# A change to a kernel

A Trainium2 kernel in raw Bass. Each change is traced through the code before it is run; then its result is given, and at the end why.

## The inputs

From the reference program:

~~~python
kernel_name = 'mk_decoder_preln_d4_seqx_r8_1fc3be'
~~~

The reference program's inputs, by name, type and shape:

~~~text
x: float32 [4, 256, 256]
ctx_1024: float32 [4, 256, 128]
fside_BxS2xS2_0: float32 [4, 256, 256]
fside_BxSx2_0: float32 [4, 256, 2]
L0_attn_norm_w: float32 [256]
L0_attn_in_proj_w: float32 [6448, 256]
L0_attn_conv_w: float32 [3072, 4]
L0_attn_conv_b: float32 [3072]
L0_attn_dt_bias: float32 [48]
L0_attn_A_log: float32 [48]
L0_attn_D_param: float32 [48]
L0_attn_inner_norm_w: float32 [3072]
L0_attn_out_proj_w: float32 [256, 3072]
L0_attn_conv_state: float32 [1, 3072, 3]
L0_attn_ssm_state: float32 [1, 48, 128, 64]
L0_xattn_Wq: float32 [128, 128]
L0_xattn_bq: float32 [128]
L0_xattn_Wk: float32 [128, 128]
L0_xattn_bk: float32 [128]
L0_ffn_gate_w: float32 [256, 64]
L0_ffn_gate_proj: float32 [64, 256, 96]
L0_ffn_up_proj: float32 [64, 256, 96]
L0_ffn_down_proj: float32 [64, 96, 256]
L1_attn_Wq: float32 [256, 256]
L1_attn_bq: float32 [256]
L1_attn_Wk: float32 [256, 256]
L1_attn_bk: float32 [256]
L1_attn_Wv: float32 [256, 256]
L1_attn_bv: float32 [256]
L1_attn_Wo: float32 [256, 256]
L1_attn_bo: float32 [256]
L1_xattn_in_proj_w: float32 [256, 128]
L1_xattn_conv_w: float32 [256, 4]
L1_xattn_conv_b: float32 [256]
L1_xattn_x_proj_w: float32 [40, 256]
L1_xattn_dt_proj_w: float32 [256, 8]
L1_xattn_dt_proj_b: float32 [256]
L1_xattn_A_log: float32 [256, 16]
L1_xattn_D: float32 [256]
L1_ffn_weight: float32 [256, 256]
L1_ffn_bias: float32 [256]
L2_attn_Wq: float32 [256, 256]
L2_attn_Wk: float32 [64, 256]
L2_attn_Wv: float32 [64, 256]
L2_attn_Wo: float32 [256, 256]
L2_ffn_w_r: float32 [256]
L2_ffn_b_r: float32 []
L2_ffn_w1: float32 [256, 1024]
L2_ffn_b1: float32 [1024]
L2_ffn_w2: float32 [1024, 256]
L2_ffn_b2: float32 [256]
L3_attn_W_in: float32 [8224, 256]
L3_attn_W_out: float32 [256, 2048]
L3_attn_gamma: float32 [2048]
L3_attn_beta: float32 [2048]
L3_attn_D: float32 [32, 64]
L3_xattn_Wq: float32 [256, 256]
L3_xattn_Wkv: float32 [128, 512]
L3_xattn_Wout: float32 [256, 256]
L3_xattn_bout: float32 [256]
L3_ffn_wg: float32 [256, 8]
L3_ffn_w1: float32 [8, 128, 256]
L3_ffn_w2: float32 [8, 256, 128]
~~~

## The kernel

This version passes the check below. Parts that the changes do not touch are left out, as marked.

~~~python
from contextlib import ExitStack
import numpy as np
import concourse.bass as bass
from concourse import mybir
F32 = mybir.dt.float32
BF16 = mybir.dt.bfloat16
ALU = mybir.AluOpType
ACT = mybir.ActivationFunctionType
AX = mybir.AxisListType.X
P = 128
B = 4
S = 256
# ... lines 13 to 16 left out
CTX = 128
# ... lines 18 to 22 left out
WARM_UP = 56
SEM_BASE = 110
SEM_EARLY, SEM_LATE = 250, 251
class Stage:
# ... lines 27 to 30 left out
    def sem(self, *names):
        new = [self.nc.alloc_semaphore(f"{self.name}_{n}", num=SEM_BASE + len(self.sems) + i)
               for i, n in enumerate(names)]
        self.sems += new
        return new if len(new) > 1 else new[0]
    def sbuf(self, name, shape, dtype=F32):
        return self.stack.enter_context(self.nc.sbuf_tensor(f"{self.name}_{name}", shape, dtype))
    def psum(self, name, shape, dtype=F32):
# ... lines 39 to 48 left out
def in_order(engine, sem):
    count = [0]
    def link(instruction):
        count[0] += 1
        instruction.then_inc(sem, 1)
        engine.wait_ge(sem, count[0])
        return instruction
    return link
def newton_rsqrt(nc, link, y, v, t):
    link(nc.vector.tensor_tensor(t, y, y, ALU.mult))
# ... lines 59 to 65 stand in the diff
        mv = st.sbuf("mv", [P, NT, 2])
        var = st.sbuf("var", [P, NT])
        logv = st.sbuf("logv", [P, NT])
# ... lines 69 to 71 left out
        v_chain, var_ready, a_chain, rstd_ready, xn_ready, transposed, copied, added = st.sem(
            "v_chain", "var_ready", "a_chain", "rstd_ready", "xn_ready", "transposed", "copied", "added")
        loaded, w_in = st.sem("loaded", "w_in")
        if rms:
            norm_w = st.sbuf("norm_w", [P, KT])
        with st.block() as block:
            @block.sync
            def _(sp):
                if rms:
                    sp.dma_start(norm_w[:, :], g["in"]["norm_w"]).then_inc(loaded, 16)
                for to, of in loads:
                    sp.dma_start(to, of).then_inc(w_in, 16)
                if loads:
                    sp.wait_ge(w_in, 16 * len(loads))
                if early:
                    sp.wait_ge(*early)
            @block.vector
            def _(dve):
                link = in_order(dve, v_chain)
                def factors(src, turn, eps, raw):
# ... lines 92 to 103 left out
                    dve.wait_ge(rstd_ready, turn)
                    newton_rsqrt(nc, link, rstd[:, :], var[:, :], tmp[:, :])
                factors(res, 1, LN_EPS, False)
                for t in range(NT):
                    nc.vector.tensor_scalar(xn[:, t, :], res[:, t, :], mv[:, t, 0:1], rstd[:, t:t + 1],
                                            ALU.subtract, ALU.mult).then_inc(xn_ready, 1)
# ... lines 110 to 116 left out
                for b in range(B):
                    dve.wait_ge(transposed, b + 1)
                    if rms:
# ... lines 120 to 123 left out
                    elif b % 2 == 0:
                        nc.vector.tensor_copy(xT[:, :, b, :], pt[:, b, :, :])
            @block.scalar
# ... lines 127 to 132 stand in the diff
                    nc.scalar.activation(rstd[:, :], logv[:, :], ACT.Exp, scale=-0.5).then_inc(rstd_ready, 1)
                if not rms:
                    for b in range(1, B, 2):
                        act.wait_ge(transposed, b + 1)
                        nc.scalar.copy(xT[:, :, b, :], pt[:, b, :, :])
            @block.gpsimd
            def _(pool):
                if rms:
# ... lines 141 to 144 left out
            def _(pe):
                for b in range(B):
                    pe.wait_ge(xn_ready, NT * rms + ST * (b + 1))
# ... lines 148 to 151 left out
                    last.then_inc(transposed, 1)
L0_H, L0_HD, L0_N, L0_CONV = 48, 64, 128, 4
# ... lines 154 to 160 stand in the diff
        w_in = wst.sbuf("w_in", [P, KT, 2 * L0_I + 2 * L0_N + L0_H])
        w_out = wst.sbuf("w_out", [P, L0_J, D])
# ... lines 163 to 194 stand in the diff
        for kind, there in (("unit", has(n - 2)), ("element", p_pe(n))):
            if there:
# ... lines 197 to 203 stand in the diff
        sg = st.sbuf("sg", [P, 2, S])
        xf = st.sbuf("xf", [P, RX, S])
        xtok = st.sbuf("xtok", [P, 2, ST, P])
        dec = st.sbuf("dec", [P, 2, 2, SC])
        ec = st.sbuf("ec", [P, 2, S])
        gg = st.sbuf("gg", [P, 2, SC])
# ... lines 210 to 214 left out
        m3 = st.sbuf("m3", [P, 2, SC])
        cT = st.sbuf("cT", [P, 2, S])
        cs = st.sbuf("cs", [L0_H, 6, S], BF16)
        bnd = st.sbuf("bnd", [P, L0_J, 3])
        btmp = st.sbuf("btmp", [P, L0_J, 2])
        neg_a = st.sbuf("neg_a", [L0_H, 1])
        small = st.sbuf("small", [P, 5, ST])
        dt, bT, hc = xn[0:L0_H, 0:6, :], xn[:, 6, :], xn[:, 7, :]
        px = st.psum("px", [P, 512])
        pz = st.psum("pz", [P, 512])
        pt = st.psum("pt", [P, 512])
        pd = st.psum("pd", [P, 2, 512])
# ... lines 227 to 234 stand in the diff
            "x_proj", "ident_done", "edge_done", "tap_done", "th_done", "xf_done", "pt_written", "pt_read", "pd_done",
            "ph_done", "dec_done", "ec_done", "gg_done", "hc_done", "xd_done", "py_done", "y_done", "sq_done",
            "sum_done", "z_done", "thz_done", "sz_done", "yg_done", "out_done", "sg_done")
        (dt_act, dt_dve, split_done, ms_done, log_done, guess, v_chain, res_done) = st.sem(
            "dt_act", "dt_dve", "split_done", "ms_done", "log_done", "guess", "v_chain", "res_done")
        EDGE = 7
        with st.block() as block:
# ... lines 242 to 253 stand in the diff
                    for q in range(L0_G):
                        for i in range(3):
                            at = 32 * q + i
# ... lines 257 to 262 stand in the diff
            @block.tensor
            def _(pe):
# ... lines 265 to 267 left out
                def project(out, c0, w, b):
                    for k in range(KT):
                        last = nc.tensor.matmul(out, w_in[:, k, c0:c0 + w], xT[:, k, b, :],
# ... lines 271 to 278 stand in the diff
                        project(px[:, 0:S], XC + n % L0_J * P, P, n // L0_J).then_inc(x_proj, 1)
                    u = n - 2
                    if has(u):
                        b, j = divmod(u, L0_J)
                        pt_free(pt_at["unit", n])
# ... lines 284 to 288 left out
                        if j == 0:
                            pe.wait_ge(rows, 16 * NROWS * (b + 1))
                        if u >= 1:
                            pe.wait_ge(dec_done, u)
                            pe.wait_ge(ec_done, u)
# ... lines 294 to 303 stand in the diff
                                         start=True, stop=True).then_inc(ph_done, 1)
                    u = n - 3
                    if has(u):
                        b, j = divmod(u, L0_J)
                        pe.wait_ge(gg_done, u + 1)
# ... lines 309 to 323 left out
                    if has(u):
                        b, j = divmod(u, L0_J)
                        pe.wait_ge(yg_done, u + 1)
                        if u == 0:
                            pe.wait_ge(w_out_in, 16)
                        if j == 0 and b >= 1:
                            pe.wait_ge(res_done, ST * b)
                        for t in range(ST):
                            last = nc.tensor.matmul(po[:, t * D:(t + 1) * D], yg[:, u % RY, t * P:(t + 1) * P],
                                                    w_out[:, j, :], start=(j == 0 and t == 0),
                                                    stop=(j == L0_J - 1 and t == ST - 1))
# ... lines 335 to 352 stand in the diff
                    if b is not None and k == 4:
                        pe.wait_ge(sum_done, (b + 1) * (L0_J - 1))
                        for t in range(ST):
                            last = nc.tensor.matmul(pt[:, S + t:S + t + 1], ssum[:, b % 2, t * P:(t + 1) * P],
                                                    g["ones"][:, 0:1], start=(t == 0), stop=(t == ST - 1))
                        last.then_inc(pt_written, 1)
            @block.scalar
            def _(act):
                nc.scalar.activation(neg_a[:, :], heads[:, 1:2], ACT.Exp).then_inc(neg_exp, 1)
                for n in range(FIRST, END):
# ... lines 363 to 368 left out
                    if has(n):
                        if n == 0:
                            act.wait_ge(pool_chain, EDGE)
# ... lines 372 to 384 left out
                    if has(u):
                        act.wait_ge(pt_written, pt_at["unit", n] + 1)
# ... lines 387 to 390 left out
                        act.wait_ge(pd_done, u + 1)
                        if u >= 2:
                            act.wait_ge(gg_done, u - 1)
                            act.wait_ge(hc_done, u - 1)
                        nc.scalar.activation(dec[:, u % 2, :, :], pd[:, :, 0:SC], ACT.Exp).then_inc(dec_done, 1)
                        act.wait_ge(ph_done, u + 1)
                        nc.scalar.activation(ec[:, u % 2, :], ph[:, 0:S], ACT.Exp).then_inc(ec_done, 1)
                    u = n - 4
                    if has(u):
# ... lines 400 to 405 left out
                        else:
                            into = sq[:, u % 2, :]
                            if j >= 3:
                                act.wait_ge(sum_done, b * (L0_J - 1) + j - 2)
                            elif b >= 1:
                                act.wait_ge(sum_done, b * (L0_J - 1))
                        nc.scalar.activation(into, xf[:, u % RX, :], ACT.Square).then_inc(sq_done, 1)
                    u = n - 3
                    if has(u):
                        act.wait_ge(z_done, u + 1)
                        if u >= 2:
                            act.wait_ge(sz_done, u - 1)
# ... lines 418 to 452 stand in the diff
                            nc.scalar.activation(dt[:, 3, :], dt[:, 2, :], ACT.Ln, bias=1.0).then_inc(dt_act, 1)
                        if bn is not None:
                            act.wait_ge(ms_done, bn + 1)
                            nc.scalar.activation(small[:, 2, :], small[:, 1, :], ACT.Ln).then_inc(log_done, 1)
                            act.wait_ge(log_done, bn + 1)
                            nc.scalar.activation(small[:, 3, :], small[:, 2, :], ACT.Exp,
                                                 scale=-0.5).then_inc(guess, 1)
                        if n < U:
                            nc.scalar.preload_act_table_set(EXP_TANH)
            @block.gpsimd
            def _(pool):
                link = in_order(pool, pool_chain)
                link(nc.gpsimd.tensor_scalar(chan[:, :, 0:5], chan[:, :, 0:5], 0.5, None, ALU.mult))
                link(nc.gpsimd.tensor_scalar(chan[:, :, 6:7], chan[:, :, 6:7], 0.5, None, ALU.mult))
                link(nc.gpsimd.tensor_tensor(bnd[:, :, :], chan[:, :, 7:10],
                                             chan[:, :, 0:1].broadcast_to([P, L0_J, 3]), ALU.mult))
                link(nc.gpsimd.tensor_tensor(btmp[:, :, 0:2], chan[:, :, 8:10],
                                             chan[:, :, 1:2].broadcast_to([P, L0_J, 2]), ALU.mult))
# ... lines 471 to 478 stand in the diff
                        nc.gpsimd.tensor_tensor(acc[:, n % RA, 0:3], acc[:, n % RA, 0:3], bnd[:, n % L0_J, :],
                                                ALU.add).then_inc(edge_done, 1)
# ... lines 481 to 489 left out
                    if has(u):
                        b, j = divmod(u, L0_J)
                        if j >= 1:
                            pool.wait_ge(sq_done, u + 1)
                            if j >= 2:
                                pool.wait_ge(sum_done, b * (L0_J - 1) + j - 1)
                            nc.gpsimd.tensor_tensor(ssum[:, b % 2, :], ssum[:, b % 2, :], sq[:, u % 2, :],
                                                    ALU.add).then_inc(sum_done, 1)
            @block.vector
# ... lines 499 to 513 stand in the diff
                    b, k = norm_step(n)
                    if b is not None and k == 7:
                        dve.wait_ge(guess, b + 1)
                        newton_rsqrt(nc, link, small[:, 3, :], small[:, 1, :], small[:, 4, :])
                        dve.wait_ge(out_done, (b + 1) * L0_J)
# ... lines 519 to 523 left out
                    if has(v):
                        bv, jv = divmod(v, L0_J)
                        dve.wait_ge(ec_done, v + 1)
                        if v >= 1:
                            dve.wait_ge(xd_done, v)
# ... lines 529 to 539 stand in the diff
                    w = n - 4
                    if has(w):
                        dve.wait_ge(thz_done, w + 1)
# ... lines 543 to 549 left out
                    if has(v):
                        dve.wait_ge(hc_done, v + 1)
                        dve.wait_ge(xf_done, v + 1)
                        dve.wait_ge(pt_written, pt_at["unit", v + 2] + 1)
# ... lines 554 to 567 left out
                    if has(v):
                        dve.wait_ge(xd_done, v + 1)
                        dve.wait_ge(py_done, v + 1)
                        nc.vector.tensor_tensor(xf[:, v % RX, :], xf[:, v % RX, :], py[:, 0:S],
                                                ALU.add).then_inc(y_done, 1)
                    b, k = norm_step(n)
                    if b is not None and k == 5:
# ... lines 575 to 610 stand in the diff
def res4(res):
    return res[:, :, :].rearrange("p (b t) d -> p b t d", b=B)
def warm_up(nc, out, identb, maskT, n=WARM_UP):
    for _ in range(n):
        nc.tensor.matmul(out, identb[:, :], maskT[:, :], start=True, stop=True)
def split_rows(nc, link, c, r1, r2, parts, done):
    link(nc.vector.tensor_copy(parts[0], c))
    link(nc.vector.tensor_tensor(r1, c, parts[0], ALU.subtract))
# ... lines 619 to 624 left out
def row3(rows, h, groups, n=3):
    at = 32 * (h % groups)
    return rows[at:at + n, h // groups, :]
def log_decays(nc, outs, rowsL, rowsR, heads, groups, identb, maskT, last_rows=()):
    pairs = [(out, row3(rowsL, h, groups, 6), row3(rowsR, h, groups, 6)) for out, h in zip(outs, heads)]
    for out, left, right in pairs:
        nc.tensor.matmul(out[:, 0:S], left[:, 0:P], right, start=True, stop=False)
    for out, left, right in pairs:
        nc.tensor.matmul(out[:, S:S + P], left[:, P:S], right[:, P:S], start=False, stop=False)
    for out, lhs, rhs in last_rows:
        nc.tensor.matmul(out, lhs, rhs, start=True, stop=True)
    for out, left, right in pairs:
        last = nc.tensor.matmul(out.rearrange("p (n c) -> p n c", c=P)[:, 0:3:2, :], identb[:, :],
                                maskT[:, None, :].broadcast_to([P, 2, P]), start=False, stop=True)
    return last
def context_mix(nc, g):
    res, xT, I = g["res"], g["xT"], g["in"]
    with Stage(nc, "l0xw") as wst:
# ... lines 643 to 645 left out
        with Stage(nc, "l0x") as st:
# ... lines 647 to 654 left out
            proj, qk_done, energy, max_done, att_done, v_chain, scaled, transp, attT_done, mixed, added = st.sem(
                "proj", "qk_done", "energy", "max_done", "att_done", "v_chain", "scaled", "transp", "attT_done",
                "mixed", "added")
            with st.block() as block:
# ... lines 659 to 694 left out
                def _(act):
                    for b in range(B + 1):
# ... lines 697 to 704 left out
                        if b >= 1:
# ... lines 706 to 708 left out
                            nc.scalar.copy(attT[:, (b - 1) % 2, :, :], pT[:, (b - 1) % 2, :, :]).then_inc(attT_done, 1)
# ... lines 710 to 734 left out
MOE_E, MOE_K, MOE_F, MOE_UNROLL, MOE_RING = 64, 8, 96, 32, 6
MOE_BIG = 2.0 ** 63
def mixture(nc, g):
    res, xT, I = g["res"], g["xT"], g["in"]
    TOK = B * S
    with Stage(nc, "moe") as wst:
# ... lines 741 to 744 left out
        with Stage(nc, "moer") as st:
# ... lines 746 to 751 left out
            loaded, logits, v_chain, shifted, exp_done = st.sem("loaded", "logits", "v_chain", "shifted", "exp_done")
            with st.block() as block:
# ... lines 754 to 773 left out
                def _(dve):
# ... lines 775 to 779 left out
                    nc.vector.tensor_tensor(rest[:, :, :], pl[:, :, :], across(small[:, 0, :, None]),
                                            ALU.subtract).then_inc(shifted, 1)
# ... lines 782 to 798 left out
        with nc.Fori(0, MOE_E // MOE_UNROLL) as turn, Stage(nc, "moee") as st:
            R, U = MOE_RING, MOE_UNROLL
# ... lines 801 to 821 left out
            loads = st.sem(*[f"loaded{r}" for r in range(R)])
            (cast, wt_ready, g_done, u_done, g_read, u_read, exp_done, one_plus, ln_done, inv_done, gated, h_done,
             o_done, o_act, o_dve, used) = st.sem(
                "cast", "wt_ready", "g_done", "u_done", "g_read", "u_read", "exp_done", "one_plus", "ln_done",
                "inv_done", "gated", "h_done", "o_done", "o_act", "o_dve", "used")
            with st.block() as block:
                @block.sync
                def _(sp):
                    for e in range(U):
                        if e >= R:
                            sp.wait_ge(cast, e - R + 1)
                        sp.dma_start(wf[:, e % R, :, :], I["moe_up"][turn * U + e]).then_inc(loads[e % R], 16)
# ... lines 834 to 957 left out
PAIRS = ((0, 0), (0, 1), (1, 0), (1, 1), (0, 2), (2, 0))
# ... lines 959 to 964 left out
def head_parts(parts, H, HD):
    rows = min(P, H * HD)
# ... lines 967 to 969 left out
def project_heads(nc, g, name, items, v, stacks):
# ... lines 971 to 973 left out
    heads, hd = vaug.shape[2], vaug.shape[3] - 1
# ... lines 975 to 1082 left out
def attend(nc, g, name, H, HD, NKV, causal, scale, qparts, kparts, stacks, vaug, w_out, b_out):
    res, ident, identb = g["res"], g["ident"], g["identb"]
    R6 = 6 * HD
    qs, ks = stacks
# ... lines 1087 to 1096 left out
    with Stage(nc, name) as st:
# ... lines 1098 to 1128 left out
        with st.block() as block:
            @block.sync
            def _(sp):
                def load_stacks(u, *stacks, part=slice(0, 1), of=1):
                    for c in range(len(PAIRS)):
                        rows = slice(c, R6, len(PAIRS))
# ... lines 1135 to 1185 left out
                            last = nc.tensor.matmul(pS[:, at % 2, k, q0:q0 + P], identb[:, :], g["maskT"][:, :],
                                                    start=False, stop=True)
# ... lines 1188 to 1285 left out
            def _(dve):
# ... lines 1287 to 1293 left out
                def normalized(at):
                    u, q = at // NQ, at % NQ
                    dve.wait_ge(quad_turned, at + 1)
                    heads = pX[:, 0:ST * P].rearrange("p (t h d) -> p t h d", t=ST, h=4)
# ... lines 1298 to 1348 left out
def causal_attention(nc, g):
    I, xT = g["in"], g["xT"]
    H, HD = 16, 16
    src = xT[:, :, :, :].rearrange("p k b s -> p k (b s)")
    with Stage(nc, "l1") as st:
        w = st.sbuf("w", [P, KT, 4, D])
        bias = st.sbuf("bias", [P, 2, KT])
        rows = st.sbuf("rows", [P, 2, D])
# ... lines 1357 to 1364 left out
def rotary_attention(nc, g):
    I, xT = g["in"], g["xT"]
    H, HD, NKV = 32, 8, 8
# ... lines 1368 to 1383 left out
def positional_cross(nc, g):
    I, xT = g["in"], g["xT"]
    H, HD = 32, 8
    src = xT[:, :, :, :].rearrange("p k b s -> p k (b s)")
    csrc = g["ctxT"][:, :, :].rearrange("p (k b) s -> p k (b s)", k=1)
    with Stage(nc, "l3x") as st:
        w = st.sbuf("w", [P, KT, 3, D])
        wk = st.sbuf("wk", [P, 1, 3, D])
        rows = st.sbuf("rows", [P, D])
# ... lines 1393 to 1412 left out
    I = g["in"]
# ... lines 1414 to 1453 left out
def mamba1(nc, g):
    res, xn, I = g["res"], g["xn"], g["in"]
    with Stage(nc, "m1w") as wst:
        w_in = wst.sbuf("w_in", [CTX, M1_E])
        w_x = wst.sbuf("w_x", [P, M1_ET, M1_R + 2 * M1_N])
        w_dt = wst.sbuf("w_dt", [M1_R, M1_E])
        chan = wst.sbuf("chan", [P, M1_ET, 7])
# ... lines 1461 to 1477 left out
        with Stage(nc, "m1a") as st:
# ... lines 1479 to 1483 left out
            pd = st.psum("pd", [P, 2, 512])
# ... lines 1485 to 1573 left out
        with Stage(nc, "m1b") as st:
            CH, NCH, R = M1_CH, M1_N // M1_CH, 3
            U = M1_ET * NCH
# ... lines 1577 to 1582 left out
            py = st.psum("py", [P, 2, M1_ET, S])
# ... lines 1584 to 1589 left out
            with st.block() as block:
# ... lines 1591 to 1656 left out
                def _(pe):
                    def turn(b):
# ... lines 1659 to 1674 left out
    res, xT, I = g["res"], g["xT"], g["in"]
# ... lines 1676 to 1730 left out
def half_tokens(nc, g, behind=(), behind_in=None):
    res, xT, I = g["res"], g["xT"], g["in"]
    with Stage(nc, "l2fw") as wst:
# ... lines 1734 to 1739 left out
        before = wst.sbuf("before", [P, ST, S])
# ... lines 1741 to 1743 left out
        with Stage(nc, "l2f") as st:
# ... lines 1745 to 1752 left out
            ph = st.psum("ph", [P, 4, 512])
# ... lines 1754 to 1831 left out
def top_experts(nc, g):
    res, xT, I = g["res"], g["xT"], g["in"]
    with Stage(nc, "l3fw") as wst:
# ... lines 1835 to 1840 left out
        with Stage(nc, "l3f") as st:
# ... lines 1842 to 1850 left out
            ph = st.psum("ph", [P, 2, 512])
# ... lines 1852 to 1854 left out
            with st.block() as block:
# ... lines 1856 to 1896 left out
                def _(dve):
# ... lines 1898 to 1904 left out
                    nc.vector.tensor_tensor(gs[:, :, :], gate[:, :, :], small[:, 0, :, None].broadcast_to([P, NT, TOP_E]),
                                            ALU.subtract).then_inc(shifted, 1)
# ... lines 1907 to 1935 left out
def quant_linear(nc, g, name, G, xT, wT, kt, out, table_next, add_to=None):
    O = 256
    GK, G4 = G * kt, G * 4
    with Stage(nc, name) as st:
# ... lines 1940 to 1942 left out
        rows = st.sbuf("rows", [P, 3, G4])
# ... lines 1944 to 1953 left out
        (v_chain, ratio, a_chain, guess, scaled, turned, q_done, q_turned, qT_done, wbc_done, wrow_ps, wrow_done,
         outp, stepped) = st.sem("v_chain", "ratio", "a_chain", "guess", "scaled", "turned", "q_done", "q_turned",
                                 "qT_done", "wbc_done", "wrow_ps", "wrow_done", "outp", "stepped")
        with st.block() as block:
            @block.scalar
            def _(act):
# ... lines 1960 to 1965 left out
                nc.scalar.copy(wrow[:, :, :], pw[:, :, :]).then_inc(wrow_done, 1)
                act.wait_ge(q_turned, 1)
                nc.scalar.copy(qT[:, :, :, :, :].rearrange("p e k n c -> p (e k n c)"), pq[:, :]).then_inc(qT_done, 1)
# ... lines 1969 to 1997 left out
                        last = nc.vector.tensor_scalar(wbc[:, e, n, :], g["ones"][:, 0:P], rows[:, 1, at:at + 1], None,
                                                       ALU.mult)
# ... lines 2000 to 2049 left out
def quant_experts(nc, g):
    res, xT, I = g["res"], g["xT"], g["in"]
    with Stage(nc, "l2xw") as wst:
# ... lines 2053 to 2057 left out
        with nc.Fori(0, B // PAIR) as turn, Stage(nc, "l2xo") as out_st:
# ... lines 2059 to 2061 left out
            with Stage(nc, "l2xs") as st:
                sig = st.sbuf("sig", [P, PAIR * ST, EXP_I])
                pt = st.psum("pt", [P, PAIR, S])
                sig_done, v_chain, a_done, turned = st.sem("sig_done", "v_chain", "a_done", "turned")
# ... lines 2066 to 2094 left out
L3_G = L3_H // HQ
def mamba3(nc, g, before=None):
    I = g["in"]
    with Stage(nc, "l3w") as wst:
        w_in = wst.sbuf("w_in", [P, KT, 4 * L3_I + L3_H])
        w_out = wst.sbuf("w_out", [P, L3_J, D + 1])
        chan = wst.sbuf("chan", [P, L3_J, 3])
        gw = wst.sbuf("gw", [P, 2, D])
# ... lines 2103 to 2109 stand in the diff
            early = nc.alloc_semaphore("l3_early", num=SEM_EARLY)
            before(weights, early)
            g["stage"] = 9
            normalize(nc, g, rows, early=(early, 16 * len(weights)))
        m = {"w_in": w_in, "w_out": w_out, "chan": chan, "gw": gw, "rowsL": rowsL, "rowsR": rowsR,
# ... lines 2115 to 2124 left out
def mamba3_heads(nc, g, name, m):
    ident, identb, maskT = g["ident"], g["identb"], g["maskT"]
    w_in, chan, rowsL, rowsR = m["w_in"], m["chan"], m["rowsL"], m["rowsR"]
    xin, xtok, yz, squares = m["xin"], m["xtok"], m["yz"], m["squares"]
    XC, ZC, BC, CC, AC = L3_COLS
    SC = S + P
    with Stage(nc, name) as st:
# ... lines 2132 to 2137 left out
        dec = st.sbuf("dec", [P, 2, 2, SC])
        gg = st.sbuf("gg", [P, 2, 2, SC])
# ... lines 2140 to 2142 left out
        pd = st.psum("pd", [P, 2, 512])
        py = st.psum("py", [P, 512])
        ptr = st.psum("ptr", [P, 512])
        (bc_proj, bc_done, z_done, sig_done, sz_done, xtr, xd_done, cb_done, diff_done, exp_done, g_done, y_done,
         ys_done, yz_done, sq_done, summed) = st.sem(
            "bc_proj", "bc_done", "z_done", "sig_done", "sz_done", "xtr", "xd_done", "cb_done", "diff_done",
            "exp_done", "g_done", "y_done", "ys_done", "yz_done", "sq_done", "summed")
        with st.block() as block:
            @block.tensor
            def _(pe):
                for j in range(L3_J + 1):
                    if j < L3_J:
# ... lines 2155 to 2164 left out
                        log_decays(nc, [pd[:, e, 0:SC] for e in range(2)], rowsL, rowsR, (2 * j, 2 * j + 1), L3_G,
                                   identb, maskT).then_inc(diff_done, 1)
# ... lines 2167 to 2202 left out
            def _(act):
                for j in range(L3_J):
# ... lines 2205 to 2212 left out
                    nc.scalar.activation(dec[:, j % 2, :, :], pd[:, :, 0:SC], ACT.Exp).then_inc(exp_done, 1)
# ... lines 2214 to 2221 left out
                    nc.scalar.activation(xd[:, j % 2, :], ptr[:, 0:S], ACT.Copy,
                                         scale=chan[:, j, 0:1]).then_inc(xd_done, 1)
# ... lines 2224 to 2265 left out
def mamba3_ends(nc, g, name, m, end, start):
    res, xT = g["res"], g["xT"]
    w_in, w_out, gw, rowsL, rowsR = m["w_in"], m["w_out"], m["gw"], m["rowsL"], m["rowsR"]
# ... lines 2269 to 2271 left out
    with Stage(nc, name) as st:
        al = st.sbuf("al", [L3_H, 3, S])
        cs = st.sbuf("cs", [L3_H, 6, S], BF16)
# ... lines 2275 to 2283 left out
        (x_in, a_proj, a_exp, v_chain, split_done, rows, proj, taken, used, var_ready, a_chain, guess, scaled,
         sums_done, gw_ready) = st.sem(
            "x_in", "a_proj", "a_exp", "v_chain", "split_done", "rows", "proj", "taken", "used", "var_ready",
            "a_chain", "guess", "scaled", "sums_done", "gw_ready")
        with st.block() as block:
# ... lines 2289 to 2306 left out
                        nc.tensor.matmul(pq[:, t, 0:1], squares[:, cols], g["ones"][:, 0:1],
                                         start=True, stop=True).then_inc(used, 1)
# ... lines 2309 to 2321 left out
                        last = nc.tensor.matmul(po[:, n, 0:D], g["ones"][:, 0:P], sums[:, n, :], start=True, stop=True)
# ... lines 2323 to 2339 left out
            def _(dve):
# ... lines 2341 to 2343 left out
                    link(nc.vector.tensor_tensor_scan(al[:, 1, :], g["ones"][0:L3_H, :], al[:, 0, :], 0.0,
                                                      ALU.mult, ALU.subtract))
                    split_rows(nc, link, al[:, 1, :], al[:, 0, :], al[:, 2, :], [cs[:, n, :] for n in range(6)],
                               split_done)
                if end is not None:
# ... lines 2349 to 2352 left out
                    nc.vector.tensor_tensor(small[:, 3, :], small[:, 1, :], small[:, 2, :],
                                            ALU.subtract).then_inc(var_ready, 1)
# ... lines 2355 to 2368 left out
                        nc.vector.tensor_scalar(wb[:, j, :], w_out[:, j, 0:D], m["chan"][:, j, 2:3], None,
                                                ALU.mult).then_inc(scaled, 1)
                    dve.wait_ge(scaled, L3_J)
                    for j in range(L3_J):
                        nc.vector.tensor_scalar(w_out[:, j, 0:D], w_out[:, j, 0:D], m["chan"][:, j, 1:2], None,
                                                ALU.mult).then_inc(scaled, 1)
# ... lines 2375 to 2382 left out
            def _(sp):
                if start is not None:
                    sp.wait_ge(split_done, 1)
                    for q in range(L3_G):
                        for n in range(3):
                            at = 32 * q + n
                            of = slice(q, L3_H, L3_G)
                            sp.dma_start(rowsR[at:at + 1, :, :], cs[of, n, :]).then_inc(rows, 16)
                            sp.dma_start(rowsL[at + 3:at + 4, :, :], cs[of, 3 + n, :]).then_inc(rows, 16)
                    sp.wait_ge(rows, 16 * 6 * L3_G)
STAGES = {0: mamba2, 1: context_mix, 2: mixture, 3: causal_attention, 4: mamba1, 5: ternary, 6: rotary_attention,
          7: quant_experts, 8: half_tokens, 9: mamba3, 10: positional_cross, 11: top_experts}
def lay_out(inputs):
# ... lines 2396 to 2401 left out
    def by_dim(heads, hd):
        n = min(P // hd, heads)
        at = np.arange(heads * hd).reshape(heads // n, n, hd)
# ... lines 2405 to 2408 left out
    o = {
        "x": np.ascontiguousarray(v["x"]),
        "ident": np.eye(P, dtype=np.float32),
# ... lines 2412 to 2418 stand in the diff
        "l0_h0": np.ascontiguousarray(v["L0_attn_ssm_state"][0].swapaxes(0, 1)).reshape(L0_N, L0_I),
        "l0_chan": tiles(np.concatenate([
            v["L0_attn_conv_w"], v["L0_attn_conv_b"][:, None], np.repeat(v["L0_attn_D_param"], L0_HD)[:, None],
            v["L0_attn_inner_norm_w"][:, None], v["L0_attn_conv_state"][0]], axis=1)),
        "l0_heads": np.stack([v["L0_attn_dt_bias"], v["L0_attn_A_log"]], axis=1),
# ... lines 2424 to 2480 left out
def load_context(nc, g):
    with Stage(nc, "context") as st:
        loaded = st.sem("loaded")
# ... lines 2484 to 2488 left out
def build(nc, I, out, stages=range(12)):
    ctx = ExitStack()
    g = {"in": I}
    def sbuf(name, shape, dtype=F32):
        return ctx.enter_context(nc.sbuf_tensor(name, shape, dtype))
    with ctx:
# ... lines 2495 to 2505 left out
        with Stage(nc, "start") as st:
            loaded = st.sem("loaded")
            with st.block() as block:
# ... lines 2509 to 2512 left out
                def _(sp):
                    sp.dma_start(res[:, :, :], I["x"].rearrange("b (t p) d -> p (b t) d", p=P)).then_inc(loaded, 16)
                    sp.dma_start(g["ident"][:, :], I["ident"]).then_inc(loaded, 16)
                    sp.dma_start(g["identb"][:, :], I["identb"]).then_inc(loaded, 16)
                    sp.dma_start(g["maskT"][:, :], I["maskT"]).then_inc(loaded, 16)
                    sp.dma_start(g["mask"][:, :], I["mask"]).then_inc(loaded, 16)
                    sp.wait_ge(loaded, 16 * 5)
        for n in stages:
# ... lines 2521 to 2525 left out
            if n == 8 and 9 in stages:
                mamba3(nc, g, before=lambda loads, sem: half_tokens(nc, g, loads, sem))
            elif n != 9 or 8 not in stages:
                STAGES[n](nc, g)
        with Stage(nc, "end") as st:
            stored = st.sem("stored")
# ... lines 2532 to 2541 left out
    I = {name: nc.dram_tensor(f"in_{name}", a.shape, mybir.dt.from_np(a.dtype), kind="ExternalInput").ap()
         for name, a in arrays.items()}
# ... lines 2544 to 2547 left out
~~~

## The check

Each version is built for the chip and then run in the instruction-level simulator with its race detector on. The run must end, and the outputs must be finite and agree with the reference within bounds. A version can fail by a data race, a semaphore race, a deadlock, NaN or inf, wrong values, a read of memory that it has not written, or a refusal by the build. The simulator fills memory that was never written with NaN and refuses most reads of bytes that still belong to an earlier tile. The race detector takes semaphore waits and drains, with what follows from them, as order. Queue order serves between TensorE's matmuls and transposes, except in the row-tile case below; on another engine it does not order a compute instruction's write after an earlier compute instruction's read, whatever the distance. It also counts as data races, when nothing orders them, two engines on one PSUM bank and 32-partition quadrant, reads included; two matmuls from different row tiles of one tiling mode into one bank and quadrant; and two Pool instructions in which different Q7 cores both read or both write the same 16 partitions, the cores being counted from each operand's start partition. A wait on an engine's compute instruction covers its earlier compute instructions. Most reads of SBUF or PSUM bytes last written under another tensor's name are refused, padding included.

## Change 1, to the kernel above

~~~diff
--- before.py
+++ after.py
@@ -59,7 +59,7 @@
     link(nc.vector.tensor_tensor(t, t, v, ALU.mult))
     link(nc.vector.tensor_scalar(t, t, -0.5, 1.5, ALU.mult, ALU.add))
     link(nc.vector.tensor_tensor(y, y, t, ALU.mult))
-def normalize(nc, g, loads=(), rms=False, early=None):
+def normalize(nc, g, loads=(), rms=False, early=None, ones_in=()):
     res, xn, xT = g["res"], g["xn"], g["xT"]
     with Stage(nc, f"ln{g['stage']}") as st:
         stats = st.sbuf("stats", [P, NT, 6])
@@ -127,6 +127,9 @@
             def _(act):
                 nc.scalar.preload_act_table_set(EXP_LN)
                 for turn in range(1, 2 + rms):
+                    for to in ones_in[:1] if turn == 1 else ones_in[1:]:
+                        n, groups = to.shape[0], to.shape[1]
+                        nc.scalar.copy(to, g["ones"][0:n, None, :].broadcast_to([n, groups, S]))
                     act.wait_ge(var_ready, turn)
                     nc.scalar.activation(logv[:, :], var[:, :], ACT.Ln).then_inc(a_chain, 1)
                     act.wait_ge(a_chain, turn)
@@ -154,7 +157,8 @@
 L0_I = L0_H * L0_HD
 HQ = 16
 L0_J = L0_I // P
-L0_G = L0_H // HQ
+L0_G = 4
+L0_HQ = L0_H // L0_G
 def mamba2(nc, g):
     I = g["in"]
     with Stage(nc, "l0w") as wst:
@@ -163,32 +167,39 @@
         h0 = wst.sbuf("h0", [P, L0_I])
         chan = wst.sbuf("chan", [P, L0_J, 10])
         heads = wst.sbuf("heads", [L0_H, 2])
-        rowsL = wst.sbuf("rowsL", [70, 2, HQ, S], BF16)
-        rowsR = wst.sbuf("rowsR", [70, 2, HQ, S], BF16)
-        normalize(nc, g, [(heads[:, :], I["l0_heads"]), (w_in[:, :, :], I["l0_w_in"]), (chan[:, :, :], I["l0_chan"])],
-                  rms=True)
-        mamba2_stream(nc, g, w_in, w_out, h0, chan, heads, rowsL, rowsR)
-def mamba2_stream(nc, g, w_in, w_out, h0, chan, heads, rowsL, rowsR):
+        pick = wst.sbuf("pick", [102, P], BF16)
+        rowsL = wst.sbuf("rowsL", [102, 2, L0_HQ, S], BF16)
+        rowsR = wst.sbuf("rowsR", [102, 2, L0_HQ, S], BF16)
+        normalize(nc, g, [(heads[:, :], I["l0_heads"]), (w_in[:, :, :], I["l0_w_in"]), (chan[:, :, :], I["l0_chan"]),
+                          (pick[:, :], I["l0_pick"])],
+                  rms=True, ones_in=[rows[:, slot, :, :] for slot in range(2) for rows in (rowsL, rowsR)])
+        mamba2_stream(nc, g, w_in, w_out, h0, chan, heads, pick, rowsL, rowsR)
+def mamba2_stream(nc, g, w_in, w_out, h0, chan, heads, pick, rowsL, rowsR):
     res, xT, xn, ident, identb, maskT = g["res"], g["xT"], g["xn"], g["ident"], g["identb"], g["maskT"]
     I = g["in"]
     SC = S + P
     XC, BC, CC, DT = L0_I, 2 * L0_I, 2 * L0_I + L0_N, 2 * L0_I + 2 * L0_N
     U = B * L0_J
-    FIRST, END = -13, U + 8
+    FIRST, END = -4, U + 8
     NROWS = 6 * L0_G
     RA, RX, RY = 3, 5, 4
     def has(u):
         return 0 <= u < U
     def p_step(n):
         if n <= 1:
-            return 0, n + 16
+            return 0, {-4: (3,), -3: (4, 5, 6), -2: (8,), -1: (10,), 0: (12,), 1: (14,)}[n]
         b, k = n // L0_J + 1, n % L0_J
-        return (b, k) if b < B else (None, k)
+        return (b, (k,)) if b < B else (None, ())
+    def dt_step(n):
+        if n <= 1:
+            return 0, range(8, 18) if n == -1 else ()
+        b, k = n // L0_J + 1, n % L0_J
+        return (b, (k,)) if b < B and 8 <= k <= 17 else (None, ())
     def norm_step(n):
         b, k = n // L0_J - 1, n % L0_J
         return (b, k) if n >= 0 and b >= 0 else (None, k)
     def p_pe(n):
-        return (p_step(n)[0] is not None and p_step(n)[1] in (3, 8, 10, 12, 14)) or \
+        return any(k in (3, 8, 10, 12, 14) for k in p_step(n)[1]) or \
             (norm_step(n)[0] is not None and norm_step(n)[1] == 4)
     pt_at, count = {}, 0
     for n in range(FIRST, END):
@@ -197,7 +208,7 @@
                 pt_at[kind, n] = count
                 count += 1
     def m3_ready(b):
-        return pt_at["element", (14 - 16) if b == 0 else (b - 1) * L0_J + 14] + 1
+        return pt_at["element", 1 if b == 0 else (b - 1) * L0_J + 14] + 1
     with Stage(nc, "l0") as st:
         acc = st.sbuf("acc", [P, RA, S])
         th = st.sbuf("th", [P, S])
@@ -227,8 +238,8 @@
         ph = st.psum("ph", [P, 512])
         py = st.psum("py", [P, 512])
         po = st.psum("po", [P, 512])
-        (h0_in, w_out_in, rows, pool_chain, neg_exp, neg_done, ones_v, ones_p) = st.sem(
-            "h0_in", "w_out_in", "rows", "pool_chain", "neg_exp", "neg_done", "ones_v", "ones_p")
+        (h0_in, w_out_in, rows, pool_chain, neg_exp, neg_done, tri_done) = st.sem(
+            "h0_in", "w_out_in", "rows", "pool_chain", "neg_exp", "neg_done", "tri_done")
         (x_proj, ident_done, edge_done, tap_done, th_done, xf_done, pt_written, pt_read, pd_done, ph_done,
          dec_done, ec_done, gg_done, hc_done, xd_done, py_done, y_done, sq_done, sum_done, z_done, thz_done,
          sz_done, yg_done, out_done, sg_done) = st.sem(
@@ -242,12 +253,7 @@
             @block.sync
             def _(sp):
                 sp.dma_start(h0[:, :], I["l0_h0"]).then_inc(h0_in, 16)
-                sp.dma_start(w_out[:, :, :], I["l0_w_out"]).then_inc(w_out_in, 16)
                 for b in range(B):
-                    if b == 0:
-                        sp.wait_ge(ones_v, 2)
-                    if b == 1:
-                        sp.wait_ge(ones_p, 2)
                     sp.wait_ge(split_done, b + 1)
                     if b >= 2:
                         sp.wait_ge(ph_done, (b - 1) * L0_J)
@@ -257,6 +263,8 @@
                             of = slice(q, L0_H, L0_G)
                             sp.dma_start(rowsR[at:at + 1, b % 2, :, :], cs[of, i, :]).then_inc(rows, 16)
                             sp.dma_start(rowsL[at + 3:at + 4, b % 2, :, :], cs[of, 3 + i, :]).then_inc(rows, 16)
+                    if b == 0:
+                        sp.dma_start(w_out[:, :, :], I["l0_w_out"]).then_inc(w_out_in, 16)
                 sp.wait_ge(rows, 16 * NROWS * B)
                 sp.wait_ge(h0_in, 16)
                 sp.wait_ge(w_out_in, 16)
@@ -271,8 +279,6 @@
                                                 start=(k == 0), stop=(k == KT - 1))
                     return last
                 for n in range(FIRST, END):
-                    if n == 0:
-                        warm_up(nc, py[:, 0:P], identb, maskT)
                     if has(n):
                         if n >= 1:
                             pe.wait_ge(tap_done, 3 * n)
@@ -294,10 +300,15 @@
                             pe.wait_ge(hc_done, u)
                         heads2 = (2 * j, 2 * j + 1)
                         left, right = rowsL[:, b % 2, :, :], rowsR[:, b % 2, :, :]
-                        log_decays(nc, [pd[:, e, 0:SC] for e in range(2)], left, right, heads2, L0_G, identb, maskT,
-                                   [(ph[e * L0_HD:(e + 1) * L0_HD, 0:S],
-                                     row3(left, h, L0_G)[:, 0:L0_HD], row3(right, h, L0_G))
-                                    for e, h in enumerate(heads2)]).then_inc(pd_done, 1)
+                        pairs = [(pd[:, e, :], row3(left, h, L0_G, 6), row3(right, h, L0_G, 6))
+                                 for e, h in enumerate(heads2)]
+                        for out, lhs, rhs in pairs:
+                            nc.tensor.matmul(out[:, 0:S], lhs[:, 0:P], rhs, start=True, stop=False)
+                        for out, lhs, rhs in pairs:
+                            last = nc.tensor.matmul(out[:, S:SC], lhs[:, P:S], rhs[:, P:S], start=False, stop=True)
+                        last.then_inc(pd_done, 1)
+                        two = slice(64 * (j % 2), 64 * (j % 2) + 35)
+                        nc.tensor.matmul(ph[:, 0:S], pick[two, :], right[two, j // 2, :], start=True, stop=True)
                         if u == 0:
                             pe.wait_ge(h0_in, 16)
                         nc.tensor.matmul(ph[:, S:2 * S], h0[:, j * P:(j + 1) * P], cT[:, b % 2, :],
@@ -335,18 +346,18 @@
                         last.then_inc(out_done, 1)
                     if p_pe(n):
                         pt_free(pt_at["element", n])
-                    b, k = p_step(n)
+                    b, ks = p_step(n)
                     if b is not None:
-                        if k == 3:
+                        if 3 in ks:
                             project(pt[0:L0_H, S:2 * S], DT, L0_H, b).then_inc(pt_written, 1)
-                        if k == 8:
+                        if 8 in ks:
                             project(pt[:, S:2 * S], BC, L0_N, b).then_inc(pt_written, 1)
-                        if k == 10:
+                        if 10 in ks:
                             project(pt[:, S:2 * S], CC, L0_N, b).then_inc(pt_written, 1)
-                        if k == 12:
+                        if 12 in ks:
                             nc.tensor.matmul(pt[:, S:2 * S], bT[:, 0:P], cT[:, b % 2, :],
                                              start=True, stop=True).then_inc(pt_written, 1)
-                        if k == 14:
+                        if 14 in ks:
                             nc.tensor.matmul(pt[:, S:S + P], bT[:, P:S], cT[:, b % 2, P:S],
                                              start=True, stop=True).then_inc(pt_written, 1)
                     b, k = norm_step(n)
@@ -418,35 +429,35 @@
                         nc.scalar.activation(thz[:, u % 2, :], pz[:, 0:S], ACT.Tanh, scale=0.5).then_inc(thz_done, 1)
                     if p_pe(n):
                         act.wait_ge(pt_written, pt_at["element", n] + 1)
-                    b, k = p_step(n)
+                    b, ks = p_step(n)
                     bn, kn = norm_step(n)
                     if b is not None:
-                        if k == 3:
+                        if 3 in ks:
                             if b >= 1:
                                 act.wait_ge(split_done, b)
                             nc.scalar.activation(dt[:, 0, :], pt[0:L0_H, S:2 * S], ACT.Identity,
                                                  bias=heads[:, 0:1]).then_inc(pt_read, 1)
-                        if k == 4:
+                        if 4 in ks:
                             act.wait_ge(pt_read, pt_at["element", n - 1] + 1)
                             nc.scalar.activation(dt[:, 1, :], dt[:, 0, :], ACT.Abs).then_inc(dt_act, 1)
-                        if k == 5:
+                        if 5 in ks:
                             act.wait_ge(dt_act, 3 * b + 1)
                             nc.scalar.activation(dt[:, 2, :], dt[:, 1, :], ACT.Exp, scale=-1.0).then_inc(dt_act, 1)
-                        if k == 8:
+                        if 8 in ks:
                             nc.scalar.copy(bT[:, :], pt[:, S:2 * S]).then_inc(pt_read, 1)
-                        if k == 10:
+                        if 10 in ks:
                             if b >= 2:
                                 act.wait_ge(ph_done, (b - 1) * L0_J)
                             nc.scalar.copy(cT[:, b % 2, :], pt[:, S:2 * S]).then_inc(pt_read, 1)
-                        if k == 12:
+                        if 12 in ks:
                             if b >= 2:
                                 act.wait_ge(gg_done, (b - 1) * L0_J)
                             nc.scalar.copy(m3[:, b % 2, 0:S], pt[:, S:2 * S]).then_inc(pt_read, 1)
-                        if k == 14:
+                        if 14 in ks:
                             nc.scalar.copy(m3[:, b % 2, S:SC], pt[:, S:S + P]).then_inc(pt_read, 1)
                     if bn is not None and kn == 4:
                         nc.scalar.copy(small[:, 0, :], pt[:, S:S + ST]).then_inc(pt_read, 1)
-                    if (b is not None and k == 6) or (bn is not None and kn == 6):
+                    if (b is not None and 6 in ks) or (bn is not None and kn == 6):
                         nc.scalar.preload_act_table_set(EXP_LN)
                         if b is not None:
                             act.wait_ge(dt_act, 3 * b + 2)
@@ -471,8 +482,6 @@
                 link(nc.gpsimd.tensor_tensor(bnd[:, :, 0:2], bnd[:, :, 0:2], btmp[:, :, :], ALU.add))
                 link(nc.gpsimd.tensor_tensor(btmp[:, :, 0:1], chan[:, :, 9:10], chan[:, :, 2:3], ALU.mult))
                 link(nc.gpsimd.tensor_tensor(bnd[:, :, 0:1], bnd[:, :, 0:1], btmp[:, :, 0:1], ALU.add))
-                nc.gpsimd.memset(rowsL[:, 1, :, :], 1.0).then_inc(ones_p, 1)
-                nc.gpsimd.memset(rowsR[:, 1, :, :], 1.0).then_inc(ones_p, 1)
                 for n in range(FIRST, END):
                     if has(n):
                         pool.wait_ge(ident_done, n + 1)
@@ -499,15 +508,13 @@
             def _(dve):
                 link = in_order(dve, v_chain)
                 dt_steps = [0]
-                def dt_step(instruction):
+                def dt_link(instruction):
                     dt_steps[0] += 1
                     instruction.then_inc(dt_dve, 1)
                 def tap(u, c):
                     a, w = acc[:, u % RA, L0_CONV - 1 - c:S], chan[:, u % L0_J, c:c + 1]
                     nc.vector.scalar_tensor_tensor(out=a, in0=px[:, 0:S - (L0_CONV - 1 - c)], scalar=w, in1=a,
                                                    op0=ALU.mult, op1=ALU.add).then_inc(tap_done, 1)
-                nc.vector.memset(rowsL[:, 0, :, :], 1.0).then_inc(ones_v, 1)
-                nc.vector.memset(rowsR[:, 0, :, :], 1.0).then_inc(ones_v, 1)
                 dve.wait_ge(neg_exp, 1)
                 nc.vector.tensor_scalar(neg_a[:, :], neg_a[:, :], -1.0, None, ALU.mult).then_inc(neg_done, 1)
                 for n in range(FIRST, END):
@@ -529,11 +536,17 @@
                         nc.vector.tensor_tensor(hc[:, :], ec[:, v % 2, :], ph[:, S:2 * S], ALU.mult).then_inc(hc_done, 1)
                         if jv == 0:
                             dve.wait_ge(pt_read, m3_ready(bv))
+                            diag = m3[:, bv % 2, :].rearrange("p (n c) -> p n c", c=P)[:, 0:3:2, :]
+                            nc.vector.scalar_tensor_tensor(
+                                out=diag, in0=maskT[:, None, :].broadcast_to([P, 2, P]), scalar=0.0, in1=diag,
+                                op0=ALU.is_ge, op1=ALU.mult).then_inc(tri_done, 1)
+                            dve.wait_ge(tri_done, bv + 1)
                         if v >= 1:
                             dve.wait_ge(py_done, v)
-                        nc.vector.tensor_tensor(gg[:, :, :], dec[:, v % 2, :, :],
-                                                m3[:, bv % 2, None, :].broadcast_to([P, 2, SC]),
-                                                ALU.mult).then_inc(gg_done, 1)
+                        nc.vector.scalar_tensor_tensor(
+                            out=gg[:, :, :], in0=dec[:, v % 2, :, :], scalar=1.0,
+                            in1=m3[:, bv % 2, None, :].broadcast_to([P, 2, SC]),
+                            op0=ALU.min, op1=ALU.mult).then_inc(gg_done, 1)
                     if has(n):
                         dve.wait_ge(edge_done, n + 1)
                         tap(n, 0)
@@ -575,36 +588,36 @@
                         dve.wait_ge(pt_read, pt_at["element", n - 1] + 1)
                         nc.vector.tensor_scalar(small[:, 1, :], small[:, 0, :], 1.0 / L0_I, LN_EPS, ALU.mult,
                                                 ALU.add).then_inc(ms_done, 1)
-                    b, k = p_step(n)
-                    if b is not None and 8 <= k <= 17:
+                    b, ks = dt_step(n)
+                    for k in ks:
                         if k == 8:
                             dve.wait_ge(dt_act, 3 * b + 3)
                             if b == 0:
                                 dve.wait_ge(neg_done, 1)
-                            dt_step(nc.vector.scalar_tensor_tensor(out=dt[:, 4, :], in0=dt[:, 0, :], scalar=0.0,
+                            dt_link(nc.vector.scalar_tensor_tensor(out=dt[:, 4, :], in0=dt[:, 0, :], scalar=0.0,
                                                                    in1=dt[:, 3, :], op0=ALU.max, op1=ALU.add))
                         else:
                             dve.wait_ge(dt_dve, dt_steps[0])
                         if k == 9:
-                            dt_step(nc.vector.tensor_scalar(dt[:, 5, :], dt[:, 4, :], neg_a[:, 0:1], None, ALU.mult))
+                            dt_link(nc.vector.tensor_scalar(dt[:, 5, :], dt[:, 4, :], neg_a[:, 0:1], None, ALU.mult))
                         if k == 10:
-                            dt_step(nc.vector.tensor_tensor_scan(dt[:, 0, :], g["ones"][0:L0_H, :], dt[:, 5, :], 0.0,
+                            dt_link(nc.vector.tensor_tensor_scan(dt[:, 0, :], g["ones"][0:L0_H, :], dt[:, 5, :], 0.0,
                                                                  ALU.mult, ALU.add))
                         if k == 11:
                             if b >= 1:
                                 dve.wait_ge(rows, 16 * NROWS * b)
-                            dt_step(nc.vector.tensor_copy(cs[:, 0, :], dt[:, 0, :]))
+                            dt_link(nc.vector.tensor_copy(cs[:, 0, :], dt[:, 0, :]))
                         if k == 12:
-                            dt_step(nc.vector.tensor_tensor(dt[:, 1, :], dt[:, 0, :], cs[:, 0, :], ALU.subtract))
+                            dt_link(nc.vector.tensor_tensor(dt[:, 1, :], dt[:, 0, :], cs[:, 0, :], ALU.subtract))
                         if k == 13:
-                            dt_step(nc.vector.tensor_copy(cs[:, 1, :], dt[:, 1, :]))
+                            dt_link(nc.vector.tensor_copy(cs[:, 1, :], dt[:, 1, :]))
                         if k == 14:
-                            dt_step(nc.vector.tensor_tensor(dt[:, 2, :], dt[:, 1, :], cs[:, 1, :], ALU.subtract))
+                            dt_link(nc.vector.tensor_tensor(dt[:, 2, :], dt[:, 1, :], cs[:, 1, :], ALU.subtract))
                         if k == 15:
-                            dt_step(nc.vector.tensor_copy(cs[:, 2, :], dt[:, 2, :]))
+                            dt_link(nc.vector.tensor_copy(cs[:, 2, :], dt[:, 2, :]))
                         if k == 16:
                             nc.vector.tensor_scalar(cs[:, 3, :], cs[:, 0, :], -1.0, None, ALU.mult)
-                            dt_step(nc.vector.tensor_scalar(cs[:, 4, :], cs[:, 1, :], -1.0, None, ALU.mult))
+                            dt_link(nc.vector.tensor_scalar(cs[:, 4, :], cs[:, 1, :], -1.0, None, ALU.mult))
                         if k == 17:
                             nc.vector.tensor_scalar(cs[:, 5, :], cs[:, 2, :], -1.0, None,
                                                     ALU.mult).then_inc(split_done, 1)
@@ -2103,7 +2116,7 @@
         rowsL = wst.sbuf("rowsL", [38, HQ, S], BF16)
         rowsR = wst.sbuf("rowsR", [38, HQ, S], BF16)
         weights = [(w_in[:, :, :], I["l3_w_in"]), (w_out[:, :, 0:D], I["l3_w_out"]), (chan[:, :, :], I["l3_chan"])]
-        rows = [(rowsL[:, :, :], I["ones_rows"][0:38]), (rowsR[:, :, :], I["ones_rows"][0:38])]
+        rows = [(rowsL[:, :, :], I["ones_rows"]), (rowsR[:, :, :], I["ones_rows"])]
         if before is None:
             normalize(nc, g, weights + rows)
         else:
@@ -2412,7 +2425,8 @@
         "identb": np.eye(P, dtype=np.float32).astype(bf16),
         "maskT": np.where(i[:, None] > i[None, :], NEG, 0.0).astype(bf16),
         "mask": np.where(i[:, None] < i[None, :], NEG, 0.0).astype(bf16),
-        "ones_rows": np.ones((70, HQ, S), bf16),
+        "ones_rows": np.ones((38, HQ, S), bf16),
+        "l0_pick": ((i[:102, None] % 32 < 3) & (i[:102, None] // 32 % 2 == i[None, :] // L0_HD)).astype(bf16),
         "norm_w": col(v["L0_attn_norm_w"]),
         "l0_w_in": tiles(v["L0_attn_in_proj_w"].T),
         "l0_w_out": tiles(v["L0_attn_out_proj_w"].T),
~~~

### Trace

1. The hunks in order.
- `normalize` gains `ones_in`. ACT copies `g["ones"]` into the listed row tensors, the first in turn 1 and the other three in turn 2.
- `L0_G` goes from 3 to 4 and `L0_HQ` = 12 appears. `rowsL`/`rowsR` become [102, 2, 12, S], and `pick` [102, 128] is loaded.
- `FIRST` goes from -13 to -4. `p_step` returns tuples, `dt_step` is new, and `m3_ready(0)` is re-indexed.
- Semaphores `ones_v`, `ones_p` go and `tri_done` comes.
- SP drops the waits on ones and issues `w_out` after the rows of b = 0.
- PE loses `warm_up` on `py`. The `pd` banks lose the mask matmuls, and `ph[:, 0:S]` comes from one `pick` matmul.
- ACT tests `in ks`. Pool and DVE lose their memsets.
- DVE masks the diagonal blocks of `m3` and clamps `dec` with `min`. The dt chain of b = 0 runs at n = -1.
- `ones_rows` shrinks to [38, 16, S] and `l0_pick` is added.

2. Space and shapes. Each row tensor falls from 2*16*256*2 = 16384 to 2*12*256*2 = 12288 bytes per partition. `pick` adds 256, so the stage shrinks. `ones_rows` [38, HQ, S] equals the destination `[38, HQ, S]` in `mamba3`.

3. Do the copies of ones cover everything, in time? `to` is [102, 12, 256], and the source is `g["ones"][0:102, None, :]` broadcast over 12. `g["ones"]` has S columns, since the scan pairs `g["ones"][0:L0_H, :]` with `dt[:, 5, :]`. With `rms` the turns are 1 and 2, so one and then three copies run: all four slots. ACT may write SBUF, and fp32 to bf16 is a plain cast. The copies carry no semaphore. They end inside the normalize stage's block, and the consumers sit in the next stage, as for the `xT` writes of `normalize`, which also carry none. The setup of `g["ones"]` and the block's exit code are left out.

4. Head indexing. `row3` gives `at = 32 * (h % 4)` and column `h // 4`. For j = 0, heads 0, 1 use rows 0 and 32, column 0. For j = 1, heads 2, 3 use rows 64 and 96, column 0. For j = 23, heads 46, 47 use rows 64 and 96, column 11. The last row is 96 + 5 = 101, within 102. SP's `slice(q, 48, 4)` yields 12 heads, h = q + 4c, placed at column c, which agrees. Is start partition 96 legal for PE operands? The Trainium skill's TensorE page lists start partitions 0/32/64/96 and packs four K=32 row tiles, so it is.

5. The `pick` matmul. `two` is rows 0..34 or 64..98, so K = 35 starts at 0 or 64. `l0_pick` is one where `i % 32 < 3` and `i // 32 % 2` equals the column's half: rows 0..2 and 64..66 feed columns 0..63, rows 32..34 and 96..98 feed 64..127. The result is the sum of the three parts of `cs` for head 2j in the lower half and 2j+1 in the upper, as before. Rows 3..31 of `right` meet zero weights; could they be NaN? They hold ones from step 3, under the name `rowsR`. The column `right[two, j // 2, :]` matches (2j)//4.

6. Row tiles on one bank. In one unit, e = 0 and e = 1 go to separate `pd` banks. Unit u+1 uses other row tiles on the same banks, but PE first does `pe.wait_ge(dec_done, u)`, and ACT's `dec` follows `pd_done`. For `ph`, the K=35 matmul and the K=128 `h0` matmul differ in tiling mode. Across units, row tile 0 then 64 is separated by `ec_done` and `hc_done` waits. Both therefore close by semaphore.

7. `pd` flags. The first matmul, `start=True`, clears the bits of the whole bank; the second, `start=False`, writes S:SC with clear bits and so overwrites. Columns 128:256 are never named by a `stop=True` matmul. In the replaced code the `0:3:2` view also skipped them and ACT read them, so that read is not new. `pd_done` now sits on e = 1's second matmul, and a wait on it covers e = 0's earlier ones.

8. `pt` slots with the new schedule. `pt_at`: element -4 is 0, -2 is 1, -1 is 2, 0 is 3, 1 is 4; unit 2 is 5, unit 3 is 6, element 3 is 7. `m3_ready(0)` = 5, after both `m3` copies at ACT n = 0 and 1. ACT at n = -3 waits for `pt_at["element", -4] + 1` = 1, runs Abs (dt_act 1), waits 1, runs Exp (2), then the 6 branch waits 2 and runs Ln (3). Code order 4, 5, 6 fits. Every n from -4 to 1 is a dict key. For n >= 2, `(k,)` gives the old steps; past the end `()` matches nothing. The body of `pt_free` is left out; its argument is the slot index.

9. The dt burst on DVE at n = -1. k = 8 waits dt_act 3 and `neg_done`; each of 9..17 waits `dt_dve` at the current count. k = 17 posts `split_done` 1. The local helper is now `dt_link`, so `dt_step(n)` reaches the outer function. Later batches keep one step per n; k = 11 with b = 1 waits rows 16*24 = 384, all of batch 0, before `split_done` 2. So batch 1's DMA increments cannot fill batch 0's wait.

10. Is there a cycle at the start? DVE n = -1 needs only ACT n = -3 and PE n = -4. SP then sends 24 row DMAs and `w_out`. PE n = 0 sends x_proj and the k = 12 matmul, behind ACT's `cT` copy at n = -1. PE n = 1 waits tap_done 3, from DVE n = 0, which needs Pool's edge of unit 0 and ACT's ident. Nothing there waits on the k = 14 element of n = 1. Unit 0 at PE n = 2 finds rows on their way, and `w_out_in` is awaited later. It closes.

11. Row reuse. For b >= 2, SP waits `ph_done` (b-1)*24. `ph_done` is posted by the `h0` matmul, which follows the `pd` and `pick` reads of that unit.

12. The `m3` mask. `diag` picks columns 0:128 and 256:384 of 384, the blocks with key and query in the same half. `maskT` is NEG where partition > column, so `is_ge 0.0` keeps query >= key, as the mask matmul did. It runs once per batch, at v = 0, 24, 48, 72, after `pt_read`, and `tri_done` bv+1 is awaited before `gg`. ACT's rewrite of the slot waits `gg_done` (b-1)*24, behind all readers. The in-place access is element for element.

13. Can the unmasked exponent harm? Where the key exceeds the query the difference of `cs` is positive, so Exp can overflow to inf in `dec`. Then `min` with 1.0 gives 1, times a masked zero gives 0, so no inf*0 forms. Kept entries have non-positive exponents, so the clamp changes only rounding. `dec` has `gg` as its printed reader. An intermediate inf is possible, depending on the drawn decay, but the outputs stay finite.

14. Removed parts. The `py` warm-up posted no semaphore, and `ones_v`/`ones_p` have lost all their waits. Pool's `EDGE` = 7 counts only the seven linked instructions, which all remain.

15. Weighing. No certain fault was found. The riskiest new access is the K = 35 read of `right[two, ...]`, whose filler rows close on the `ones_in` copies in `normalize`. Next is the overflowing `dec`, which closes on `op0=ALU.min`. Remaining doubt lies in the left-out lines and in the intermediate inf. The forecast is a pass.

Verdict before the run: it passes the check (chance of passing: 79 in 100).

### Result

The version produced NaN or inf.

~~~text
NonfiniteError: dt.float32@l0_pd_set:[[1024, 128], [512, 2], [1, 384]]_acted has 3210 nonfinite elements, 3.265380859375%
~~~

## Why change 1 failed

Another version passed the same check. Against the failing version (the hunks that bear on the fault; one other is left out):

~~~diff
--- before.py
+++ after.py
@@ -305,10 +305,14 @@
                         for out, lhs, rhs in pairs:
                             nc.tensor.matmul(out[:, 0:S], lhs[:, 0:P], rhs, start=True, stop=False)
                         for out, lhs, rhs in pairs:
-                            last = nc.tensor.matmul(out[:, S:SC], lhs[:, P:S], rhs[:, P:S], start=False, stop=True)
-                        last.then_inc(pd_done, 1)
+                            nc.tensor.matmul(out[:, S:SC], lhs[:, P:S], rhs[:, P:S], start=False, stop=False)
                         two = slice(64 * (j % 2), 64 * (j % 2) + 35)
                         nc.tensor.matmul(ph[:, 0:S], pick[two, :], right[two, j // 2, :], start=True, stop=True)
+                        for out, lhs, rhs in pairs:
+                            last = nc.tensor.matmul(out[:, 0:SC].rearrange("p (n c) -> p n c", c=P)[:, 0:3:2, :],
+                                                    identb[:, :], maskT[:, None, :].broadcast_to([P, 2, P]),
+                                                    start=False, stop=True)
+                        last.then_inc(pd_done, 1)
                         if u == 0:
                             pe.wait_ge(h0_in, 16)
                         nc.tensor.matmul(ph[:, S:2 * S], h0[:, j * P:(j + 1) * P], cT[:, b % 2, :],
@@ -536,17 +540,11 @@
                         nc.vector.tensor_tensor(hc[:, :], ec[:, v % 2, :], ph[:, S:2 * S], ALU.mult).then_inc(hc_done, 1)
                         if jv == 0:
                             dve.wait_ge(pt_read, m3_ready(bv))
-                            diag = m3[:, bv % 2, :].rearrange("p (n c) -> p n c", c=P)[:, 0:3:2, :]
-                            nc.vector.scalar_tensor_tensor(
-                                out=diag, in0=maskT[:, None, :].broadcast_to([P, 2, P]), scalar=0.0, in1=diag,
-                                op0=ALU.is_ge, op1=ALU.mult).then_inc(tri_done, 1)
-                            dve.wait_ge(tri_done, bv + 1)
                         if v >= 1:
                             dve.wait_ge(py_done, v)
-                        nc.vector.scalar_tensor_tensor(
-                            out=gg[:, :, :], in0=dec[:, v % 2, :, :], scalar=1.0,
-                            in1=m3[:, bv % 2, None, :].broadcast_to([P, 2, SC]),
-                            op0=ALU.min, op1=ALU.mult).then_inc(gg_done, 1)
+                        nc.vector.tensor_tensor(gg[:, :, :], dec[:, v % 2, :, :],
+                                                m3[:, bv % 2, None, :].broadcast_to([P, 2, SC]),
+                                                ALU.mult).then_inc(gg_done, 1)
                     if has(n):
                         dve.wait_ge(edge_done, n + 1)
                         tap(n, 0)
~~~

The change dropped the `maskT` matmuls that `log_decays` had added to `pd` before the exponential. Where the partition (key) exceeds the column (query) in the two diagonal blocks, a decay exponent is a positive difference of cumulative sums. Unmasked, it reaches `nc.scalar.activation(dec[:, u % 2, :, :], pd[:, :, 0:SC], ACT.Exp)`, and fp32 Exp overflows to inf for arguments above about 88.7.

The message names that read, `l0_pd` with pattern [1024,128],[512,2],[1,384], and the activated result. 3210 of 128·2·384 = 98304 elements is 3.2654 %. The exposed triangles hold 2·2·128·127/2 = 32512 elements, so 3210 fits as their far corners (likely; the message gives no positions).

The deciding rule is the check's "NaN or inf", which the message shows applied to an intermediate result. `op0=ALU.min` and the masked `m3` act only after Exp, on DVE.

The first hunk shown adds `maskT` to `pd` again, with `pd_done` after it, and so cures the overflow. The second hunk shown removes the clamp and `m3` mask, then unneeded. In the passing kernel the last loop of `log_decays` gave this protection.

By the code's arithmetic a chip's result would not suffer: min(inf, 1) is 1, times a masked zero is 0. Only the checker objects; not run on a chip.

The trace in hindsight. Step 13 reached the place and let it go: "An intermediate inf is possible, depending on the drawn decay, but the outputs stay finite." It assumed that only outputs count, although the check lists "NaN or inf" as a failure without limiting it to outputs. The printed code gave two signs. The old mask stood before `ACT.Exp`. The new `op0=ALU.min` with `scalar=1.0` has use only where `dec` exceeds 1, in the unmasked triangle, where up to 127 steps of decay add up. The drawn decays are not printed, so overflow was probable rather than certain, yet step 15 ranked it behind row filler that had closed.

Step 7 is also incomplete. `out[:, S:SC]` is columns 256:384, so columns 0:256, not only 128:256, are never named by a `stop=True` matmul; 0:128 was newly so. The message does not complain of this, and the Trainium skill's PSUM page says `last_mm` has no observable effect on hardware.

Step 12's mask logic holds; it merely acts after the Exp.

To carry over. When a change moves a mask from before an exponential to after it, check the range of the unmasked argument at the exponential itself: a later clamp keeps the outputs finite but not the intermediate that this check inspects.
